# A change to a kernel

A Trainium2 kernel in raw Bass. Each change is traced through the code before it is run; then its result is given, and at the end why.

## The inputs

From the reference program:

~~~python
kernel_name = 'mk_adaln_d1_jaxref_r4_08ee38'
~~~

The reference program's inputs, by name, type and shape:

~~~text
L0_attn_x: float32 [4, 1024, 256]
L0_attn_wq: float32 [256, 256]
L0_attn_bq: float32 [256]
L0_attn_wk: float32 [256, 256]
L0_attn_bk: float32 [256]
L0_attn_wv: float32 [256, 256]
L0_attn_bv: float32 [256]
L0_attn_wg: float32 [256, 256]
L0_attn_bg: float32 [256]
L0_attn_wo: float32 [256, 256]
L0_attn_bo: float32 [256]
L0_attn_wd: float32 [16, 256]
L0_attn_bd: float32 [16]
L0_attn_gamma: float32 [256]
L0_attn_beta: float32 [256]
L0_ffn_norm_weight: float32 [256]
L0_ffn_router_w: float32 [8, 256]
L0_ffn_sw1: float32 [256, 1024]
L0_ffn_sb1: float32 [1024]
L0_ffn_sw2: float32 [1024, 256]
L0_ffn_sb2: float32 [256]
L0_ffn_ew1: float32 [8, 256, 1024]
L0_ffn_eb1: float32 [8, 1024]
L0_ffn_ew2: float32 [8, 1024, 256]
L0_ffn_eb2: float32 [8, 256]
L0_c: float32 [4, 256]
L0_wmod: float32 [256, 1536]
~~~

## The kernel

This version passes the check below. Parts that the changes do not touch are left out, as marked.

~~~python
from contextlib import ExitStack
import numpy as np
import concourse.bass as bass
from concourse import mybir
F32 = mybir.dt.float32
BF16 = mybir.dt.bfloat16
I32 = mybir.dt.int32
U32 = mybir.dt.uint32
ALU = mybir.AluOpType
ACT = mybir.ActivationFunctionType
AX = mybir.AxisListType
P = 128
B, T, E = 4, 1024, 256
H = 16
HD = E // H
NT = B * T // P
TB = T // P
KC = E // P
NE = 8
HID = 1024
HC = HID // P
# ... lines 22 to 39 left out
OPEN = 1
SLOTS = 2 * B * T + NE * P
NTILE = SLOTS // P
def constants():
# ... lines 44 to 51 left out
    ident = np.eye(P, dtype=f)
    relu = np.maximum(np.arange(P)[:, None] - np.arange(P)[None, :], 0).astype(f)
    before = (np.arange(P)[:, None] < np.arange(P)[None, :]).astype(f)
    same_head = (np.arange(P)[:, None] // HD == np.arange(P)[None, :] // HD).astype(f) / f(HD)
    hi, lo = (k // 8 * 8).astype(f), (k % 8).astype(f)
    one = np.ones(T, f)
    kext = (np.stack([one] + [hi] * 3 + [lo] * 3 + [one] * 3).view(np.uint32) >> 16).astype(np.uint16)
# ... lines 59 to 67 stand in the diff
    def __init__(self, eng, sem, alone=None):
        self.eng, self.sem, self.n, self.base, self.alone = eng, sem, 0, 0, alone
    def start(self, base):
        self.base, self.n = base, 0
# ... lines 72 to 75 left out
    def apart(self, ins):
        self.n += 1
        ins.then_inc(self.sem, 1)
        self.eng.wait_ge(self.sem, self.alone(self.eng, self.base + self.n))
def build(nc, a, out, dbg=None, upto=99):
    ctx = ExitStack()
    with ctx:
        def sb(name, shape, dt=F32):
            return ctx.enter_context(nc.sbuf_tensor(name, shape, dt))
        def sem(name):
            return ctx.enter_context(nc.semaphore(name))
        def dram(name, shape, dt=F32):
            return nc.dram_tensor(name, shape, dt).ap() if not dbg else nc.dram_tensor(name, shape, dt, kind="ExternalOutput").ap()
        qkS = dram("qkS", [B, 2, 3, E, T], BF16)
        qeS = dram("qeS", [B, H, N_EXT, T], BF16)
        vS = dram("vS", [B, P, TB, H * 32])
        gS = dram("gS", [B, E, T])
        oS = dram("oS", [B, E, T])
        ldS = dram("ldS", [B, H])
# ... lines 95 to 102 stand in the diff
        hib = [t[:, :] for t in bank]
        max_ps = hib[0:2]
        out_ps = hib[2:4]
        X = sb("X", [P, NT, E])
        W = sb("W", [P, NE, 2, 2048])
        ident = sb("ident", [P, P])
        ones = sb("ones", [P, P])
        relu_t = sb("relu_t", [P, P])
        head_avg = sb("head_avg", [P, P])
        wT = sb("wT", [P, 5, KC, E])
        rows = sb("rows", [P, 4, B, E])
# ... lines 114 to 124 left out
        def region(e, k, n, dt=F32):
            ap = W[:, :, :, :].rearrange("p e w x -> p (e w x)")[:, e * 4096 + k:e * 4096 + k + n]
            return ap if dt == F32 else ap.bitcast(dt)
# ... lines 128 to 158 left out
        misc = sb("misc", [P, 4, E])
        qrow = misc[0:H, :, :].rearrange("p k e -> p (k e)")
# ... lines 161 to 198 left out
        PR, MK, OH1, OH2, P2, MM, TOT, EXC, POS = (route(i) for i in range(9))
# ... lines 200 to 205 left out
        ntf = region(4, 2816, NE)
        nti = region(4, 2824, NE, I32)
        tinc = region(4, 2832, NE)
        tslot = region(4, 2840, NE)
        etf = region(4, 2848, 80)
# ... lines 211 to 228 stand in the diff
        Yt = [wT[:, 4, i, :] for i in range(2)]
# ... lines 230 to 237 stand in the diff
        s_wtr = sem("weights_transposed")
        s_wev = sem("weights_copied")
        s_ce = sem("c_exp")
        s_sc = sem("c_silu")
# ... lines 242 to 255 left out
        s_vev = sem("v_copied")
        s_gate = sem("gate_made")
        s_cosm = sem("rope_cos_part")
        s_rr = sem("roped")
# ... lines 260 to 262 left out
        s_p3 = sem("part3")
# ... lines 264 to 266 left out
        s_mean = sem("h_mean")
        s_z16 = sem("decay_logit")
        s_zb = sem("decay_z")
# ... lines 270 to 281 left out
        s_mc = sem("max_combined")
# ... lines 283 to 299 left out
        s_gt = sem("gated")
# ... lines 301 to 305 left out
        s_nst = sem("n_stored")
        s_ntr = sem("n_transposed")
        s_nT = sem("n_copied")
# ... lines 309 to 312 left out
        s_g2 = sem("shared_down")
        s_g2m = sem("shared_scaled")
        s_g2e = sem("shared_added")
        s_c3 = sem("front_a_chain")
        s_c3b = sem("front_b_chain")
# ... lines 318 to 336 stand in the diff
        s_xtr = sem("x_tile_transposed")
        s_xT = sem("x_tile_copied")
        s_u2 = sem("expert_up_half")
        s_hn = sem("hidden_copied")
        s_htr = sem("hidden_transposed")
        s_hr = sem("hidden_relu")
# ... lines 343 to 354 stand in the diff
            if not isinstance(count, int):
                if eng not in count_reg:
                    count_reg[eng] = eng.alloc_register(f"count{len(count_reg)}")
                eng.reg_add(count_reg[eng], count, 0)
                count = count_reg[eng]
            eng.wait_ge(s_ones, 1)
            return count
# ... lines 362 to 364 left out
        def _(sp):
            for opened in (s_ldo, s_pout, s_gout, s_vout, s_qeo, s_od[0], s_od[1], s_mrow):
                sp.nop().then_inc(opened, OPEN)
            def cst(dst, src):
                sp.dma_start(dst, src).then_inc(s_cst, 16)
# ... lines 370 to 397 left out
            with sp.Fori(0, B) as b:
                for c in range(4):
                    w, oc = c // 2, c % 2
                    sp.wait_ge(s_p3, OPEN + 4 * b + c + 1)
                    sp.dma_start(qkS[bass.ds(b, 1), w, :, P * oc:P * oc + P, :].rearrange("o k p t -> p (o k) t"),
                                 pb[:, c, :, :]).then_inc(s_pout, 16)
                sp.wait_ge(s_gate, OPEN + 4 * b + 4)
# ... lines 405 to 407 left out
                sp.wait_ge(s_vev, OPEN + 4 * b + 4)
# ... lines 409 to 413 left out
                for r0, r1, src in ((0, 3, 0), (3, 6, 0), (6, 9, 3)):
                    sp.dma_start(qeS[bass.ds(b, 1), :, r0:r1, :].rearrange("o h r t -> h (o r) t"),
                                 qeb[:, src:src + 3, :]).then_inc(s_qeo, 16)
            sp.wait_ge(s_ldo, OPEN + 16 * B)
            sp.dma_start(LDb[:, :], ldS.rearrange("b h -> (b h)").unsqueeze(0).broadcast_to([P, B * H])).then_inc(s_ldb, 16)
# ... lines 419 to 422 left out
            for i in range(4):
                for h in range(GH):
                    sp.dma_start(stackK[i][ROW_M:ROWS_FAR, h, :], a["c_kext"].bitcast(BF16)).then_inc(s_kx, 16)
            def load_stack(b, hg):
                for j in range(6):
                    for w, part, st in ((0, Q_PART[j], stackQ[hg]), (1, K_PART[j], stackK[hg])):
                        src = qkS[bass.ds(b, 1), w, part, 64 * hg:64 * hg + 64, :].rearrange("o (h d) t -> d (o h) t", d=HD)
# ... lines 430 to 472 left out
            def store_inverses(b0, b1, count):
                sp.dma_start(rS[b0:b1, :, :].rearrange("b h (q x) -> (h q) b x", x=P), sums[:, b0:b1, :]).then_inc(s_ro, 16)
                sp.wait_ge(s_ro, count)
            def load3(b):
                sp.dma_start(OT, oS[bass.ds(b, 1), :, :].rearrange("o (c p) t -> p (o c) t", p=P)).then_inc(s_ot, 16)
                for h in range(H):
                    sp.dma_start(RB[HD * (h % 8):HD * (h % 8) + HD, h // 8, :],
                                 rS[bass.ds(b, 1), h, :].broadcast_to([HD, T])).then_inc(s_rb, 16)
                sp.dma_start(GT, gS[bass.ds(b, 1), :, :].rearrange("o (c p) t -> p (o c) t", p=P)).then_inc(s_ot, 16)
            def guarded(b, last):
                for hg in range(HG):
# ... lines 484 to 489 left out
                    if last and hg == 3:
# ... lines 491 to 495 left out
                        sp.dma_start(sb2_row, a["L0_ffn_sb2"].unsqueeze(0).broadcast_to([P, E])).then_inc(s_sw, 16)
                        sp.dma_start(nw_row, a["L0_ffn_norm_weight"].unsqueeze(0).broadcast_to([P, E])).then_inc(s_sw, 16)
# ... lines 498 to 501 left out
            def body3(b, last):
# ... lines 503 to 506 left out
                sp.dma_start(nS[bass.ds(b * T, T), :].rearrange("(t p) e -> p t e", p=P), H2).then_inc(s_nst, 16)
# ... lines 508 to 511 left out
            sp.wait_ge(s_inv, 2)
            store_inverses(B - 1, B, 32)
            with sp.Fori(1, B - 1) as b:
                body3(b, False)
# ... lines 516 to 533 stand in the diff
                         a["L0_ffn_eb2"].rearrange("e o -> (e o)").unsqueeze(0).broadcast_to([P, NE * E])).then_inc(s_eb2, 16)
            sp.wait_ge(s_tix, 1)
            sp.wait_ge(s_nst, 16 * B)
            load_expert(4)
            load_expert(5)
# ... lines 539 to 552 stand in the diff
            g = nc.gpsimd
            for opened in (s_cosm, s_dec, s_qe):
                pool.nop().then_inc(opened, OPEN)
            chain = Chain(pool, s_pool, apart)
            g.memset(ones[:, :], 1.0).then_inc(s_ones, 1)
            pool.wait_ge(s_cst, 16 * build.n_cst)
            POOL_CH = 8
            with pool.Fori(0, B) as b:
                chain.start(b * POOL_CH)
                for c in range(4):
                    pool.wait_ge(s_qkev, 8 * b + 2 * c + 2)
                    if c:
                        pool.wait_ge(s_rr, OPEN + 4 * b + c)
# ... lines 566 to 572 left out
                pool.wait_ge(s_qeo, apart(pool, OPEN + 48 * b))
# ... lines 574 to 580 left out
                g.nop().then_inc(s_qe, 1)
# ... lines 582 to 596 left out
            def pool3(b):
                chain.start(POOL3 + 2 * b)
                bb = bass.ds(b, 1)
                if not isinstance(b, int):
                    pool.wait_ge(s_g2e, apart(pool, OPEN + 4 * b - 4))
                chain.apart(g.tensor_tensor(gabo, rows[:, 0, bb, :].rearrange("p o e -> p (o e)"), bo_row[:, :], ALU.mult))
                xb = X[:, bass.ds(b * TB, TB), :]
                g.tensor_tensor(xb, xb, gabo.unsqueeze(1).broadcast_to([P, TB, E]), ALU.add).then_inc(s_xbo, 1)
                pool.wait_ge(s_h2, b + 1)
                chain.apart(g.tensor_tensor(gbsb, rows[:, 3, bb, :].rearrange("p o e -> p (o e)"), sb2_row, ALU.mult))
                g.tensor_tensor(xb, xb, gbsb.unsqueeze(1).broadcast_to([P, TB, E]), ALU.add).then_inc(s_xsb, 1)
            POOL3 = B * POOL_CH
            pool.wait_ge(s_sw, 64)
# ... lines 610 to 653 stand in the diff
            for opened in (s_relu, s_hT):
                act.nop().then_inc(opened, OPEN)
            act.wait_ge(s_wev, 6)
            s.activation(cE, smallT[:, 48:56].rearrange("p (c b) -> p c b", c=KC), ACT.Exp, scale=-1.0).then_inc(s_ce, 1)
            act.wait_ge(s_var, 1)
            s.activation(tmpB[:, :], tmpA[:, :], ACT.Sqrt).then_inc(s_sq, 1)
            with act.Fori(0, B) as b:
                for half in range(2):
                    for fc in range(KC):
                        n = 2 * half + fc
                        act.wait_ge(s_tr, apart(act, OPEN + 4 * b + n + 1))
                        if n == 0:
                            act.wait_ge(s_proj, OPEN + 17 * b)
                            act.wait_ge(s_mean, apart(act, OPEN + b))
# ... lines 668 to 671 left out
                def part1(c):
                    act.wait_ge(s_rr, OPEN + 4 * b + c + 1)
                    if c == 0:
                        act.wait_ge(s_pout, OPEN + 64 * b)
                    s.copy(pb[:, c, 0, :], rope_r[:, c % 2, :]).then_inc(s_p1, 1)
                def part2(c):
                    act.wait_ge(s_r1, 4 * b + c + 1)
                    s.copy(pb[:, c, 1, :], rope_r[:, c % 2, :]).then_inc(s_p2, 1)
                for j in range(8):
# ... lines 681 to 683 left out
                    if j == 0:
                        act.wait_ge(s_rr, OPEN + 4 * b)
                        act.wait_ge(s_cosm, OPEN + 4 * b)
                    s.activation(qs[:, c, 512 * half:512 * half + 512], hib[j % 4], ACT.Identity,
                                 bias=fcol[:, 2 * w + oc:2 * w + oc + 1], scale=0.25 if w == 0 else 1.0).then_inc(s_qkev, 1)
# ... lines 689 to 693 left out
                for j in range(8, 12):
                    act.wait_ge(s_proj, OPEN + 17 * b + j + 1)
                    if j == 8:
                        act.wait_ge(s_gate, OPEN + 4 * b)
                    oc, half = (j - 8) // 2, j % 2
                    s.activation(ge[:, j - 8, :], hib[j % 4], ACT.Exp, bias=fcol[:, 6 + oc:7 + oc], scale=-1.0).then_inc(s_gexp, 1)
# ... lines 700 to 704 left out
                act.wait_ge(s_zb, OPEN + b + 1)
                s.activation(lt[:, 1:2], lt[:, 0:1], ACT.Exp, scale=-1.0).then_inc(s_e16, 1)
                act.wait_ge(s_pd, b + 1)
                s.activation(lt[:, 3:4], lt[:, 2:3], ACT.Exp, scale=-8.0 * LN2).then_inc(s_e16, 1)
# ... lines 709 to 713 left out
            def out_copy(gr, qh):
                act.wait_ge(s_pv, BLOCKS * gr + 8 * qh + 8 + 4)
                act.wait_ge(s_od[qh], OPEN + 128 * gr)
                s.copy(Os[qh], out_ps[qh]).then_inc(s_oev, 1)
            def act_slot(b, hg):
                gr = base_of(b) + hg
                for i in range(GH):
                    hcol = b * H + (GH * hg + i)
                    s.activation(Dec[hg % 2][:, i, :], relu_t[:, :], ACT.Exp, scale=LDb[:, bass.ds(hcol, 1)]).then_inc(s_dect, 1)
# ... lines 723 to 729 left out
            act.nop().then_inc(s_exp, 2)
            act.nop().then_inc(s_oev, 2)
            with act.Fori(0, B) as b:
                for hg in range(HG):
                    if hg < 2:
                        act.wait_ge(s_dec, apart(act, OPEN + 16 * base_of(b)))
                    else:
                        act.wait_ge(s_dec, apart(act, OPEN + 16 * (base_of(b) + hg - 1)))
                    act_slot(b, hg)
            def act_shared(b):
                for half in range(2):
                    for hc in range(HC):
                        n = HC * half + hc
                        act.wait_ge(s_g1, 16 * b + n + 1)
                        if hc == 0:
                            act.wait_ge(s_g2, OPEN + 4 * b + 2 * half)
                        s.activation(HT[:, hc, :], hib[n % 2], ACT.Relu, bias=sb1c[:, hc:hc + 1]).then_inc(s_relu, 1)
            def act3b(b):
                for n in range(4):
                    act.wait_ge(s_ntr, 4 * b + n + 1)
                    half, fc = n // 2, n % 2
                    s.copy(NTr[:, fc, 512 * half:512 * half + 512], low[n]).then_inc(s_nT, 1)
# ... lines 752 to 757 left out
            s.activation(PR.rearrange("p t e -> p (t e)"), LG[:, :, :].rearrange("p t e -> p (t e)"), ACT.Exp, scale=-1.0).then_inc(s_ex4, 1)
            act_shared(B - 1)
            def x_copy(i, it, u):
                act.wait_ge(s_xtr, OPEN + i + 1)
                if not (isinstance(i, int) and i < 2):
                    act.wait_ge(s_u2, 2 * i - 2)
                s.copy(XT[u % 2].rearrange("p c t -> p (c t)"), hib[2 + u % 2][:, 0:KC * P]).then_inc(s_xT, 1)
            def relu(i, u, e):
                act.wait_ge(s_htr, apart(act, i + 1))
                if not (isinstance(i, int) and i < 2):
                    act.wait_ge(s_d, apart(act, i - 1))
                for hc in range(HC):
                    s.activation(Ht[u % 2][:, hc, :], low[2 + hc // 4][:, P * (hc % 4):P * (hc % 4) + P], ACT.Relu,
                                 bias=smallT[:, bass.ds(e * HC + 56 + hc, 1)]).then_inc(s_hr, 1)
            def act5(it, first, last):
                for u in range(4):
                    i = 4 * it + u
                    e = act.value_load(ET[0:1, bass.ds(i, 1)], min_val=0, max_val=NE - 1)
                    if not last or u + 2 < 4:
                        x_copy(i + 2, it, u + 2)
                    relu(i, u, e)
            act.wait_ge(s_pos, 1)
            x_copy(0, 0, 0)
            x_copy(1, 0, 1)
            act5(0, True, False)
# ... lines 783 to 792 stand in the diff
            for i in range(5):
                dve.wait_ge(s_wtr, i + 1)
                v.tensor_copy(wT[:, i, :, :].rearrange("p c e -> p (c e)"), (low + hib)[i]).then_inc(s_wev, 1)
            dve.wait_ge(s_wtr, 6)
            v.tensor_copy(smallT[:, :], hib[1][:, 0:56 + NE * HC]).then_inc(s_wev, 1)
# ... lines 798 to 804 left out
            for c in range(KC):
                for b in range(B):
                    v.tensor_scalar(scB[:, c, b, :], ones[:, :], scT[:, c, b:b + 1], None, ALU.mult).then_inc(s_sc, 1)
# ... lines 808 to 811 left out
            for n in range(8):
                b, half = n // 2, n % 2
                dve.wait_ge(s_mod, n + 2)
                v.tensor_copy(rows[:, 2 * half:2 * half + 2, b, :], low[n % 4].rearrange("p (k e) -> p k e", k=2)).then_inc(s_modc, 1)
# ... lines 816 to 843 left out
            def batch(b, per):
                chain.start(base1 + b * per)
                for t in range(TB):
                    tt = b * TB + t
# ... lines 848 to 854 left out
                v.tensor_scalar(mean2[:, :], mean2[:, :], 1.0 / T, None, ALU.mult).then_inc(s_mean, 1)
                def rest2(c):
                    dve.wait_ge(s_p2, 4 * b + c + 1)
                    v.tensor_tensor(pb[:, c, 2, :], rope_r[:, c % 2, :], pb[:, c, 1, :], ALU.subtract).then_inc(s_p3, 1)
                for c in range(4):
                    dve.wait_ge(s_qkev, apart(dve, 8 * b + 2 * c + 2))
# ... lines 861 to 985 left out
            def tail(b):
# ... lines 987 to 989 left out
                for n in range(4):
# ... lines 991 to 995 left out
                    xx = X[:, bass.ds(b * TB + 2 * n, 2), :]
# ... lines 997 to 1008 left out
                dve.wait_ge(s_nst, 16 * b)
                dve.wait_ge(s_ntr, 4 * b)
# ... lines 1011 to 1034 left out
            def dve_shared(b, n0, n1):
                dve.wait_ge(s_xsb, b + 1)
                for n in range(n0, n1):
                    dve.wait_ge(s_g2, OPEN + 4 * b + n + 1)
                    u = U[:, n % 2, :].rearrange("p (t e) -> p t e", t=2)
                    v.tensor_tensor(u, hib[2 + n % 2].rearrange("p (t e) -> p t e", t=2),
                                    rows[:, 3, bass.ds(b, 1), :].broadcast_to([P, 2, E]), ALU.mult).then_inc(s_g2m, 1)
                    dve.wait_ge(s_g2m, OPEN + 4 * b + n + 1)
                    xx = X[:, bass.ds(b * TB + 2 * n, 2), :]
                    v.tensor_tensor(xx, xx, u, ALU.add).then_inc(s_g2e, 1)
            def dve3b(b):
                dve.wait_ge(s_lg, b + 1)
                v.tensor_copy(LG[:, bass.ds(b * TB, TB), :].rearrange("p t e -> p (t e)"), hib[3][:, 0:TB * NE]).then_inc(s_lgc, 1)
# ... lines 1048 to 1058 left out
            with dve.Fori(1, B - 1) as b:
                tail(b)
                dve_shared(b - 1, 0, 2)
                front_a(b + 1)
                dve_shared(b - 1, 2, 4)
                front_b(b + 1)
                dve3b(b)
            tail(B - 1)
# ... lines 1067 to 1073 stand in the diff
            c5(v.reciprocal(PR.rearrange(flat), PR.rearrange(flat)))
            src = PR
            for k, OH in ((0, OH1), (1, OH2)):
                m, ix = m12[:, k, :], i12[:, k, :]
                c5(v.tensor_reduce(m, src, AX.X, ALU.max))
                c5(v.tensor_tensor(MK, src, m.unsqueeze(2).broadcast_to([P, NT, NE]), ALU.is_equal))
                c5(v.tensor_tensor(MK, MK, eidx, ALU.mult))
                c5(v.tensor_reduce(ix, MK, AX.X, ALU.min))
                c5(v.tensor_tensor(OH, eidx, ix.unsqueeze(2).broadcast_to([P, NT, NE]), ALU.is_equal))
                if k == 0:
                    c5(v.scalar_tensor_tensor(P2.rearrange(flat), OH.rearrange(flat), -2.0, PR.rearrange(flat), ALU.mult, ALU.add))
                    src = P2
            v.tensor_tensor(MM.rearrange(flat), OH1.rearrange(flat), OH2.rearrange(flat), ALU.add).then_inc(s_m4, 1)
# ... lines 1087 to 1092 left out
            dve.wait_ge(s_pe4, 1)
# ... lines 1094 to 1099 left out
            c5(v.tensor_copy(ntf, nti))
            c5(v.tensor_tensor_scan(tinc, one32[:, 0:NE], ntf, 0.0, ALU.mult, ALU.add))
            c5(v.tensor_tensor(tslot, tinc, ntf, ALU.subtract))
            c5(v.tensor_scalar(tslot, tslot, float(P), None, ALU.mult))
            c5(v.tensor_tensor(EXC, EXC, tslot.unsqueeze(1).broadcast_to([P, NT, NE]), ALU.add))
            c5(v.tensor_tensor(POS.rearrange(flat), low[0][:, 0:NT * NE], EXC.rearrange(flat), ALU.add))
            for k, OH in ((0, OH1), (1, OH2)):
# ... lines 1107 to 1121 stand in the diff
                    if half == 0 and not (isinstance(i, int) and i < 2):
                        dve.wait_ge(s_htr, i - 1)
                    v.tensor_copy(Hn[u % 2][:, 512 * half:512 * half + 512], low[half]).then_inc(s_hn, 1)
            def result(i, it, u, e):
# ... lines 1126 to 1132 stand in the diff
                for u in range(4):
                    i = 4 * it + u
                    e = dve.value_load(ET[0:1, bass.ds(i, 1)], min_val=0, max_val=NE - 1)
                    if not last or u + 1 < 4:
                        hidden(i + 1, u + 1)
                    result(i, it, u, e)
            dve.wait_ge(s_pos, 1)
            dve.wait_ge(s_eb2, 16)
            hidden(0, 0)
            dve5(0, False)
# ... lines 1143 to 1162 stand in the diff
            for opened in (s_g2, s_xtr, s_tr, s_proj):
                pe.nop().then_inc(opened, OPEN)
            pe.wait_ge(s_cst, 16 * build.n_cst)
            banks = low + hib
# ... lines 1167 to 1190 left out
            def project(b, j):
                dst = hib[j % 4]
# ... lines 1193 to 1196 left out
                elif j < 16:
                    for k in range(2):
                        tt = 2 * (j - 12) + k
# ... lines 1200 to 1205 left out
            with pe.Fori(0, B) as b:
                for half in range(2):
                    for fc in range(KC):
                        n = 2 * half + fc
                        for k in range(4):
                            tt = 4 * half + k
                            pe.wait_ge(s_xh, TB * b + tt + 1)
# ... lines 1213 to 1216 left out
                for j in range(17):
                    if j == 0:
                        pe.wait_ge(s_hT, OPEN + 4 * b + 4)
                        pe.wait_ge(s_vev, OPEN + 4 * b)
                        pe.wait_ge(s_zb, OPEN + b)
# ... lines 1222 to 1225 left out
                    elif j == 16:
                        pe.wait_ge(s_vev, OPEN + 4 * b + 1)
                        pe.wait_ge(s_mean, OPEN + b + 1)
                    project(b, j)
            pe.wait_ge(s_hT, OPEN + 4 * B)
            pe.wait_ge(s_vev, OPEN + 4 * B)
            pe.wait_ge(s_zb, OPEN + B)
# ... lines 1233 to 1309 left out
            def pe3(b):
                pe.wait_ge(s_gt, b + 1)
                for n in range(4):
                    if n == 0:
                        pe.wait_ge(s_nT, 4 * b)
                    for k in range(2):
                        tt = 2 * n + k
# ... lines 1317 to 1323 stand in the diff
                    for hc in range(HC):
                        n = HC * half + hc
                        if n >= 2:
                            pe.wait_ge(s_relu, OPEN + 16 * b + n - 1)
                        else:
                            pe.wait_ge(s_relu, OPEN + 16 * b)
# ... lines 1330 to 1335 stand in the diff
                        if n == 0:
                            pe.wait_ge(s_g2m, OPEN + 4 * b)
                            pe.wait_ge(s_lgc, b + 1)
                        elif n >= 2:
                            pe.wait_ge(s_g2m, OPEN + 4 * b + n - 1)
                        for k in range(2):
                            for hc in range(HC):
# ... lines 1343 to 1348 stand in the diff
                for n in range(4):
                    half, fc = n // 2, n % 2
                    for k in range(4):
                        ins = t.transpose(low[n][:, P * k:P * k + P], H2[:, 4 * half + k, P * fc:P * fc + P], ident[:, :])
                    ins.then_inc(s_ntr, 1)
                pe.wait_ge(s_nT, 4 * b + 4)
                pe.wait_ge(s_g2m, OPEN + 4 * b)
# ... lines 1356 to 1365 left out
            with pe.Fori(1, B - 1) as b:
                pe3(b)
                pe_shared(b - 1)
                head_stats(b + 1)
                pe3b(b)
# ... lines 1371 to 1384 stand in the diff
                    pe.wait_ge(s_xT, i - 1)
                for c in range(KC):
                    ins = t.transpose(hib[2 + u % 2][:, P * c:P * c + P], Xg[u % 2][:, P * c:P * c + P], ident[:, :])
# ... lines 1388 to 1393 stand in the diff
                    else:
                        pe.wait_ge(s_hn, 2 * i + half - 1)
                    for c in range(KC):
                        ins = t.matmul(low[half], XT[u % 2][:, c, :], W[:, bass.ds(e, 1), 0, 1024 * c + 512 * half:1024 * c + 512 * half + 512].rearrange("p o x -> p (o x)"),
                                       start=c == 0, stop=c == KC - 1)
                    ins.then_inc(s_u2, 1)
            def hidden_turn(i, u):
                if isinstance(i, int) and i == 0:
                    pass
                else:
                    pe.wait_ge(s_hr, HC * i)
# ... lines 1405 to 1409 left out
            def down(i, u, e):
                if not (isinstance(i, int) and i < 2):
                    pe.wait_ge(s_y, i - 1)
                for hc in range(HC):
                    pe.wait_ge(s_hr, HC * i + hc + 1)
# ... lines 1415 to 1419 left out
            def pe5(it, last):
                e = [expert_of(4 * it + u) for u in range(4 if last else 5)]
                for u in range(4):
                    i = 4 * it + u
                    if not last or u + 2 < 4:
                        x_turn(i + 2, it + (u + 2) // 4, (u + 2) % 4)
                    hidden_turn(i, u)
                    if not last or u + 1 < 4:
# ... lines 1428 to 1440 stand in the diff
def names():
    return ["L0_attn_x", "L0_attn_wq", "L0_attn_bq", "L0_attn_wk", "L0_attn_bk", "L0_attn_wv", "L0_attn_bv",
            "L0_attn_wg", "L0_attn_bg", "L0_attn_wo", "L0_attn_bo", "L0_attn_wd", "L0_attn_bd", "L0_attn_gamma",
# ... lines 1444 to 1457 left out
~~~

## The check

Each version is built for the chip and then run in the instruction-level simulator with its race detector on. The run must end, and the outputs must be finite and agree with the reference within bounds. A version can fail by a data race, a semaphore race, a deadlock, NaN or inf, wrong values, a read of memory that it has not written, or a refusal by the build. The simulator fills memory that was never written with NaN and refuses most reads of bytes that still belong to an earlier tile.

## Change 1, to the kernel above

~~~diff
--- before.py
+++ after.py
@@ -59,9 +59,12 @@
     qrow = np.broadcast_to(k.astype(f), (H, T)).copy()
     eidx = np.broadcast_to(np.tile(np.arange(NE) - NE, NT).astype(f), (P, NT * NE)).copy()
     tile = np.broadcast_to(np.arange(NTILE).astype(f), (P, NTILE)).copy()
-    token = (np.arange(NT)[None, :] * P + np.arange(P)[:, None]).astype(np.int32)
+    lane = np.broadcast_to(np.arange(P).astype(f), (P, P)).copy()
+    place = np.broadcast_to((np.arange(2 * NT) + 1).astype(f), (P, 2 * NT)).copy()
+    part = np.arange(P).astype(f)[:, None].copy()
+    spare = (np.arange(NTILE)[None, :] * P + np.arange(P)[:, None] + P + 2 * B * T).astype(f)
     return {"c_cos": cos, "c_sin": np.ascontiguousarray(sin), "c_ident": ident, "c_relu": relu, "c_before": before,
-            "c_head": same_head, "c_kext": kext, "c_qrow": qrow, "c_token": token, "c_eidx": eidx, "c_tile": tile}
+            "c_head": same_head, "c_kext": kext, "c_qrow": qrow, "c_lane": lane, "c_place": place, "c_part": part, "c_spare": spare, "c_eidx": eidx, "c_tile": tile}
 def max_items(place):
     return min(NMAX, -(-NMAX * (place + 1) // PLACES))
 class Chain:
@@ -95,8 +98,7 @@
         sS = dram("sS", [B, H, T])
         rS = dram("rS", [B, H, T])
         nS = dram("nS", [B * T, E])
-        tokS = dram("tokS", [SLOTS, 1], I32)
-        yS = dram("yS", [SLOTS, E])
+        yS = dram("yS", [2 * B * T + SLOTS, E])
         bank = [ctx.enter_context(nc.psum_tensor(f"bank{i}", [P, 512], F32)) for i in range(4, 8)]
         score_ps = [ctx.enter_context(nc.psum_tensor(f"score{i}", [P, 2, 512], F32)) for i in range(2)]
         low = [score_ps[0][:, 0, :], score_ps[0][:, 1, :], score_ps[1][:, 0, :], score_ps[1][:, 1, :]]
@@ -211,18 +213,26 @@
         eidx = region(5, 0, 256).rearrange("p (t e) -> p t e", e=NE)
         before = region(5, 256, P)
         tile_no = region(5, 384, NTILE)
-        zero_t = region(5, 512, P, I32)
-        tokn = region(5, 640, P, I32)
-        tokf = region(5, 768, P)
+        lane = region(5, 1680, P)
+        place = region(5, 1808, 2 * NT).rearrange("p (k t) -> p k t", k=2)
+        part = region(5, 1872, 1)
+        spare = region(4, 3640, NTILE)
+        TC = 8
+        one_a = [region(5, 2048 + 512 * i, 512, BF16).rearrange("p (j x) -> p j x", j=TC) for i in range(4)]
+        one_b = [x.bitcast(BF16).rearrange("p (j v x) -> p j v x", j=TC, v=2) for x in
+                 (region(5, 512, 576), region(5, 1088, 576), misc[:, :, :].rearrange("p k e -> p (k e)")[:, 0:576],
+                  wT[:, 2:4, :, :].rearrange("p w c e -> p (w c e)")[:, 0:576])]
+        QF, RF = (region(4, 2960 + 64 * i, 64).rearrange("p (k t) -> p k t", k=2) for i in range(2))
+        POSI, QI, RI = (region(4, 3088 + 64 * i, 64, I32).rearrange("p (k t) -> p k t", k=2) for i in range(3))
+        unused, dest, token = (region(4, 3280 + NTILE * i, NTILE) for i in range(3))
+        sums4 = region(4, 3496, 2 * NTILE)
         st_words = st6[:, :, :].rearrange("p t s -> p (t s)")
         WG = mv1[:, :, :].rearrange("p t k -> p k t")
-        POSI = st_words[:, 72:136].bitcast(I32).rearrange("p (k t) -> p k t", k=2)
         ET = sb("ET", [P, 80], I32)
         TIX = st_words[:, 0:NTILE].bitcast(I32)
-        TK = sb("TK", [P, NT], I32)
+        DIX = st_words[:, NTILE:2 * NTILE].bitcast(I32)
         GI = sb("GI", [P, 4], I32)
-        SC = sb("SC", [P, 3, 4], I32)
-        PC = sb("PC", [P, 2, TB], I32)
+        DI = sb("DI", [P, 4], I32)
         Hn = [wT[:, 0:2, :, :].rearrange("p w c e -> p (w c e)"), csT[:, 1, :]]
         Ht = [wT[:, 2:4, :, :].rearrange("p w c e -> p (w c e)"), csT[:, 0, :]]
         Ht = [h.rearrange("p (c t) -> p c t", c=HC) for h in Ht]
@@ -230,8 +240,7 @@
         Xg = [misc[:, i, :] for i in range(2)]
         XT = [misc[:, 2 + i, :].rearrange("p (c t) -> p c t", c=KC) for i in range(2)]
         eb2r = rows[:, 0:2, :, :].rearrange("p k b e -> p (k b) e")
-        Yg = [[region(0, 256 * (2 * i + k), 256) for k in range(2)] for i in range(4)]
-        Vg = [region(1, 256 * i, 256) for i in range(4)]
+        Yb = [[region(2 * i + k, 0, 2048).rearrange("p (t e) -> p t e", t=TB) for k in range(2)] for i in range(2)]
         s_x = [sem(f"x_loaded{b}") for b in range(B)]
         s_cst = sem("constants_loaded")
         s_ones = sem("ones_set")
@@ -318,19 +327,17 @@
         s_c3c = sem("tail_chain")
         s_xsb = sem("x_plus_shared_bias")
         s_rc = sem("routing_tables_loaded")
-        s_wl = sem("expert_weights_loaded")
+        s_wl = [sem(f"expert_weights_loaded{e}") for e in range(NE)]
+        s_ready = sem("experts_ready")
         s_pe4 = sem("routing_counts")
         s_ex4 = sem("routing_exp")
-        s_z4 = sem("slot_table_zeroed")
-        s_zt = sem("zero_tile")
         s_m4 = sem("choice_made")
         s_pos = sem("positions_ready")
-        s_sc4 = sem("scatter_index_staged")
-        s_scat = sem("tokens_scattered")
-        s_tokl = sem("slot_tokens_loaded")
-        s_tokf = sem("slot_tokens_float")
-        s_tokt = sem("slot_tokens_transposed")
         s_tix = sem("slot_tokens_ready")
+        s_ob = sem("slot_marks")
+        s_tm = sem("slot_table_parts")
+        s_yl = [sem(f"results_loaded{i}") for i in range(2)]
+        s_w0 = sem("first_choice_weighted")
         s_eb2 = sem("expert_bias_loaded")
         s_gi = sem("gather_index_staged")
         s_gx = [sem(f"tokens_gathered{i}") for i in range(2)]
@@ -343,12 +350,10 @@
         s_d = sem("expert_down")
         s_y = sem("y_copied")
         s_yo = [sem(f"y_stored{i}") for i in range(2)]
-        s_pc = sem("combine_index_staged")
-        s_yg = [sem(f"y_gathered{i}") for i in range(4)]
-        s_v1 = sem("combined")
         s_fin = sem("x_final")
         s_out = sem("x_stored")
         s_c5 = sem("dve_chain5")
+        s_c6 = sem("dve_chain6")
         block = ctx.enter_context(nc.Block())
         count_reg = {}
         def apart(eng, count):
@@ -516,18 +521,17 @@
             body3(B - 1, True)
             def load_expert(e):
                 for k, src in ((0, a["L0_ffn_ew1"][e].rearrange("(c p) h -> p c h", p=P)), (1, a["L0_ffn_ew2"][e].rearrange("(c p) o -> p c o", p=P))):
-                    sp.dma_start(W[:, e, k, :].rearrange("p (c h) -> p c h", c=src.shape[1]), src).then_inc(s_wl, 16)
+                    sp.dma_start(W[:, e, k, :].rearrange("p (c h) -> p c h", c=src.shape[1]), src).then_inc(s_wl[e], 16)
             sp.wait_ge(s_gt, B)
             sp.dma_start(region(5, 0, 256), a["c_eidx"]).then_inc(s_rc, 16)
             sp.dma_start(before, a["c_before"]).then_inc(s_rc, 16)
             sp.dma_start(tile_no, a["c_tile"]).then_inc(s_rc, 16)
-            sp.dma_start(TK[:, :], a["c_token"]).then_inc(s_rc, 16)
+            sp.dma_start(lane, a["c_lane"]).then_inc(s_rc, 16)
+            sp.dma_start(place.rearrange("p k t -> p (k t)"), a["c_place"]).then_inc(s_rc, 16)
+            sp.dma_start(part, a["c_part"]).then_inc(s_rc, 16)
+            sp.dma_start(spare, a["c_spare"]).then_inc(s_rc, 16)
             for e in range(4):
                 load_expert(e)
-            sp.wait_ge(s_zt, 1)
-            sp.dma_start(tokS.rearrange("(i p) o -> i (p o)", p=P), zero_t[0:NTILE, :]).then_inc(s_z4, 16)
-            sp.wait_ge(s_scat, 16 * 2 * NT)
-            sp.dma_start(tokn[0:NTILE, :], tokS.rearrange("(i p) o -> i (p o)", p=P)).then_inc(s_tokl, 16)
             sp.wait_ge(s_xsb, B)
             sp.wait_ge(s_woev, 4 * B)
             sp.dma_start(eb2r.rearrange("p e o -> p (e o)"),
@@ -539,14 +543,18 @@
             sp.wait_ge(s_g2, OPEN + 4 * B)
             load_expert(6)
             load_expert(7)
-            with sp.Fori(0, NTILE // 4) as it:
-                for u in range(4):
-                    sp.wait_ge(s_y, 4 * it + u + 1)
-                    sp.dma_start(yS[bass.ds(it * (4 * P) + u * P, P), :], Yt[u % 2]).then_inc(s_yo[u % 2], 16)
-            with sp.Fori(0, B) as b:
-                sp.wait_ge(s_fin, TB * b + TB)
-                sp.dma_start(out[bass.ds(b, 1), :, :].rearrange("o (t p) e -> p (o t) e", p=P),
-                             X[:, bass.ds(b * TB, TB), :]).then_inc(s_out, 16)
+            for i in range(2):
+                sp.wait_ge(s_yo[i], 16 * NTILE // 2)
+            def load_results(b):
+                for k in range(2):
+                    sp.dma_start(Yb[b % 2][k], yS[(k * B + b) * T:(k * B + b) * T + T, :].rearrange("(t p) e -> p t e", p=P)).then_inc(s_yl[b % 2], 16)
+            load_results(0)
+            load_results(1)
+            for b in range(B):
+                sp.wait_ge(s_fin, b + 1)
+                sp.dma_start(out[b].rearrange("(t p) e -> p t e", p=P), X[:, TB * b:TB * b + TB, :]).then_inc(s_out, 16)
+                if b + 2 < B:
+                    load_results(b + 2)
             sp.wait_ge(s_out, 16 * B)
         @block.gpsimd
         def _(pool):
@@ -610,44 +618,46 @@
             pool3(0)
             with pool.Fori(1, B) as b:
                 pool3(b)
-            pool.wait_ge(s_gt, B)
-            g.memset(zero_t, 0).then_inc(s_zt, 1)
-            pool.wait_ge(s_z4, 16)
-            pool.wait_ge(s_rc, 64)
-            pool.wait_ge(s_pos, 1)
-            with pool.Fori(0, NT // 4) as it:
-                g.tensor_copy(SC[:, 0:2, :], POSI[:, :, bass.ds(it * 4, 4)]).then_inc(s_sc4, 1)
-                g.tensor_copy(SC[:, 2, :], TK[:, bass.ds(it * 4, 4)]).then_inc(s_sc4, 1)
-                pool.wait_ge(s_sc4, apart(pool, 2 * it + 2))
+            def stage_indices(dst, src, tile, count):
+                g.tensor_copy(dst[:, :], src[:, bass.ds(tile, 4)]).then_inc(s_gi, 1)
+                pool.wait_ge(s_gi, apart(pool, count) if not isinstance(count, int) else count)
+            def gather(u):
+                g.indirect_dma_start(out=Xg[u % 2], out_offset=None, in_=nS[:, :],
+                                     in_offset=bass.IndirectOffsetOnAxis(ap=GI[:, u:u + 1].bitcast(U32), axis=0)).then_inc(s_gx[u % 2], 16)
+            def scatter(u):
+                g.indirect_dma_start(out=yS[:, :], out_offset=bass.IndirectOffsetOnAxis(ap=DI[:, u:u + 1].bitcast(U32), axis=0),
+                                     in_=Yt[u % 2], in_offset=None).then_inc(s_yo[u % 2], 16)
+            def relay(e):
+                pool.wait_ge(s_wl[e], 32)
+                pool.nop().then_inc(s_ready, 1)
+            pool.wait_ge(s_tix, 1)
+            stage_indices(GI, TIX, 0, 1)
+            gather(0)
+            gather(1)
+            for e in range(NE):
+                relay(e)
+            for u in (2, 3):
+                pool.wait_ge(s_xtr, OPEN + u - 1)
+                gather(u)
+            def pool5(it, last):
+                pool.wait_ge(s_xtr, OPEN + 4 * it + 4)
+                if not last:
+                    stage_indices(GI, TIX, 4 * it + 4, 2 * it + 2)
+                    stage_indices(DI, DIX, 4 * it, 2 * it + 3)
+                else:
+                    stage_indices(DI, DIX, 4 * it, 2 * it + 2)
                 for u in range(4):
-                    for k in range(2):
-                        g.indirect_dma_start(out=tokS[:, :], out_offset=bass.IndirectOffsetOnAxis(ap=SC[:, k, u:u + 1].bitcast(U32), axis=0),
-                                             in_=SC[:, 2, u:u + 1], in_offset=None).then_inc(s_scat, 16)
-                pool.wait_ge(s_scat, 128 * it + 128)
-            pool.wait_ge(s_tix, 1)
-            pool.wait_ge(s_nst, 16 * B)
-            pool.wait_ge(s_g2, OPEN + 4 * B)
-            with pool.Fori(0, NTILE // 4) as it:
-                pool.wait_ge(s_xtr, OPEN + 4 * it)
-                g.tensor_copy(GI[:, :], TIX[:, bass.ds(it * 4, 4)]).then_inc(s_gi, 1)
-                pool.wait_ge(s_gi, apart(pool, it + 1))
-                for u in range(4):
-                    if u >= 2:
-                        pool.wait_ge(s_xtr, apart(pool, OPEN + 4 * it + u - 1))
-                    g.indirect_dma_start(out=Xg[u % 2], out_offset=None, in_=nS[:, :],
-                                         in_offset=bass.IndirectOffsetOnAxis(ap=GI[:, u:u + 1].bitcast(U32), axis=0)).then_inc(s_gx[u % 2], 16)
-            for i in range(2):
-                pool.wait_ge(s_yo[i], 16 * NTILE // 2)
-            with pool.Fori(0, B) as b:
-                pool.wait_ge(s_v1, OPEN + TB * b)
-                g.tensor_copy(PC[:, :, :], POSI[:, :, bass.ds(b * TB, TB)]).then_inc(s_pc, 1)
-                pool.wait_ge(s_pc, apart(pool, b + 1))
-                for t in range(TB):
-                    if t >= 4:
-                        pool.wait_ge(s_v1, apart(pool, OPEN + TB * b + t - 3))
-                    for k in range(2):
-                        g.indirect_dma_start(out=Yg[t % 4][k], out_offset=None, in_=yS[:, :],
-                                             in_offset=bass.IndirectOffsetOnAxis(ap=PC[:, k, t:t + 1].bitcast(U32), axis=0)).then_inc(s_yg[t % 4], 16)
+                    if not last:
+                        if u >= 2:
+                            pool.wait_ge(s_xtr, apart(pool, OPEN + 4 * it + 3 + u))
+                        gather(u)
+                    pool.wait_ge(s_y, apart(pool, 4 * it + u + 1))
+                    scatter(u)
+                for i in range(2):
+                    pool.wait_ge(s_yo[i], 32 * it + 32)
+            with pool.Fori(0, NTILE // 4 - 1) as it:
+                pool5(it, False)
+            pool5(NTILE // 4 - 1, True)
         @block.scalar
         def _(act):
             s = nc.scalar
@@ -783,10 +793,16 @@
             with act.Fori(1, NTILE // 4 - 1) as it:
                 act5(it, False, False)
             act5(NTILE // 4 - 1, False, True)
+            with act.Fori(0, B // 2) as ib:
+                for j in range(2):
+                    act.wait_ge(s_yl[j], apart(act, 32 * ib + 32))
+                    for t in range(TB):
+                        ins = s.activation(Yb[j][0][:, t, :], Yb[j][0][:, t, :], ACT.Identity, scale=WG[:, 0, bass.ds(2 * TB * ib + TB * j + t, 1)])
+                    ins.then_inc(s_w0, 1)
         @block.vector
         def _(dve):
             v = nc.vector
-            for opened in (s_p3, s_gate, s_vev, s_rr, s_g2e, s_v1, s_mean, s_zb, s_g2m, s_mc):
+            for opened in (s_p3, s_gate, s_vev, s_rr, s_g2e, s_mean, s_zb, s_g2m, s_mc):
                 dve.nop().then_inc(opened, OPEN)
             chain = Chain(dve, s_dve)
             dve.wait_ge(s_cst, 16 * build.n_cst)
@@ -1067,7 +1083,7 @@
             dve_shared(B - 2, 0, 4)
             dve3b(B - 1)
             c5 = Chain(dve, s_c5)
-            dve.wait_ge(s_rc, 64)
+            dve.wait_ge(s_rc, 112)
             dve.wait_ge(s_ex4, 1)
             flat = "p t e -> p (t e)"
             c5(v.tensor_scalar(PR.rearrange(flat), PR.rearrange(flat), 1.0, None, ALU.add))
@@ -1107,15 +1123,44 @@
                 c5(v.tensor_tensor(MK, OH, POS, ALU.mult))
                 c5(v.tensor_reduce(pf[:, k, :], MK, AX.X, ALU.add))
             c5(v.tensor_copy(POSI, pf))
+            c5(v.tensor_scalar(QI, POSI, 7, None, ALU.arith_shift_right))
+            c5(v.tensor_scalar(RI, POSI, P - 1, None, ALU.bitwise_and))
+            c5(v.tensor_copy(QF, QI))
+            c5(v.tensor_copy(RF, RI))
             c5(v.tensor_scalar(etf[:, 0:NTILE], tile_no, tinc[:, 0:1], None, ALU.is_ge))
             for e in range(1, NE - 1):
                 c5(v.scalar_tensor_tensor(etf[:, 0:NTILE], tile_no, tinc[:, e:e + 1], etf[:, 0:NTILE], ALU.is_ge, ALU.add))
             v.tensor_copy(ET[:, 0:NTILE], etf[:, 0:NTILE]).then_inc(s_pos, 1)
-            dve_shared(B - 1, 0, 4)
-            dve.wait_ge(s_tokl, 16)
-            v.tensor_copy(tokf[0:NTILE, :], tokn[0:NTILE, :]).then_inc(s_tokf, 1)
-            dve.wait_ge(s_tokt, 1)
-            v.tensor_copy(TIX, low[2][:, 0:NTILE]).then_inc(s_tix, 1)
+            def slot_marks(c):
+                k, t0 = c * TC // NT, c * TC % NT
+                if c >= 4:
+                    dve.wait_ge(s_tm, c - 3)
+                ob = one_b[c % 4]
+                c5(v.tensor_tensor(one_a[c % 4], lane.unsqueeze(1).broadcast_to([P, TC, P]),
+                                   RF[:, k, t0:t0 + TC].unsqueeze(2).broadcast_to([P, TC, P]), ALU.is_equal))
+                c5(v.tensor_tensor(ob[:, :, 1, :], tile_no.unsqueeze(1).broadcast_to([P, TC, NTILE]),
+                                   QF[:, k, t0:t0 + TC].unsqueeze(2).broadcast_to([P, TC, NTILE]), ALU.is_equal))
+                c5(v.tensor_scalar(ob[:, :, 0, :], ob[:, :, 1, :], part[:, 0:1], None, ALU.mult))
+                v.tensor_tensor(ob[:, :, 1, :], ob[:, :, 1, :], place[:, k, t0:t0 + TC].unsqueeze(2).broadcast_to([P, TC, NTILE]), ALU.mult).then_inc(s_ob, 1)
+            dve.wait_ge(s_nst, 16 * B)
+            dve.wait_ge(s_ntr, 4 * B)
+            dve.wait_ge(s_xsb, B)
+            slot_marks(0)
+            slot_marks(1)
+            dve_shared(B - 1, 0, 2)
+            for c in range(2, 2 * NT // TC):
+                slot_marks(c)
+            dve.wait_ge(s_tm, 2 * NT // TC)
+            c5(v.tensor_copy(sums4, low[2][:, 0:2 * NTILE]))
+            c5(v.scalar_tensor_tensor(dest, sums4[:, NTILE:2 * NTILE], float(P), sums4[:, 0:NTILE], ALU.mult, ALU.add))
+            c5(v.scalar_tensor_tensor(unused, sums4[:, NTILE:2 * NTILE], 0.5, spare, ALU.is_lt, ALU.mult))
+            c5(v.tensor_scalar(token, dest, float(-P), 0.0, ALU.add, ALU.max))
+            c5(v.scalar_tensor_tensor(dest, dest, float(-P), unused, ALU.add, ALU.add))
+            c5(v.tensor_copy(DIX, dest))
+            c5(v.tensor_scalar(unused, token, float(B * T), float(-B * T), ALU.is_ge, ALU.mult))
+            c5(v.tensor_tensor(token, token, unused, ALU.add))
+            v.tensor_copy(TIX, token).then_inc(s_tix, 1)
+            dve_shared(B - 1, 2, 4)
             def hidden(i, u):
                 for half in range(2):
                     dve.wait_ge(s_u2, 2 * i + half + 1)
@@ -1126,7 +1171,7 @@
                 dve.wait_ge(s_d, i + 1)
                 if u >= 2:
                     dve.wait_ge(s_yo[u % 2], 32 * it + 16)
-                else:
+                elif not isinstance(it, int) or it > 0:
                     dve.wait_ge(s_yo[u % 2], 32 * it)
                 v.tensor_tensor(Yt[u % 2], hib[u % 2][:, 0:E], eb2r[:, bass.ds(e, 1), :].rearrange("p o e -> p (o e)"), ALU.add).then_inc(s_y, 1)
             def dve5(it, last):
@@ -1143,20 +1188,18 @@
             with dve.Fori(1, NTILE // 4 - 1) as it:
                 dve5(it, False)
             dve5(NTILE // 4 - 1, True)
-            base6 = c5.n
-            with dve.Fori(0, B) as b:
-                c5.start(base6 + b * 2 * TB)
-                for t in range(TB):
-                    tt = b * TB + t
-                    y0, y1, vv = Yg[t % 4][0], Yg[t % 4][1], Vg[t % 4]
-                    dve.wait_ge(s_yg[t % 4], 64 * b + (64 if t >= 4 else 32))
-                    c5(v.tensor_scalar(vv, y0, WG[:, 0, bass.ds(tt, 1)], None, ALU.mult))
-                    ins = v.scalar_tensor_tensor(vv, y1, WG[:, 1, bass.ds(tt, 1)], vv, ALU.mult, ALU.add)
-                    ins.then_inc(s_v1, 1)
-                    dve.wait_ge(s_v1, OPEN + TB * b + t + 1)
-                    c5(v.tensor_tensor(vv, vv, rows[:, 3, bass.ds(b, 1), :].rearrange("p o e -> p (o e)"), ALU.mult))
-                    xx = X[:, bass.ds(tt, 1), :].rearrange("p o e -> p (o e)")
-                    v.tensor_tensor(xx, xx, vv, ALU.add).then_inc(s_fin, 1)
+            with dve.Fori(0, B // 2) as ib:
+                for j in range(2):
+                    y0, y1 = Yb[j]
+                    dve.wait_ge(s_w0, 2 * ib + j + 1)
+                    for t in range(TB):
+                        ins = v.scalar_tensor_tensor(y1[:, t, :], y1[:, t, :], WG[:, 1, bass.ds(2 * TB * ib + TB * j + t, 1)], y0[:, t, :], ALU.mult, ALU.add)
+                    ins.then_inc(s_c6, 1)
+                    dve.wait_ge(s_c6, 4 * ib + 2 * j + 1)
+                    v.tensor_tensor(y1, y1, rows[:, 3, bass.ds(2 * ib + j, 1), :].broadcast_to([P, TB, E]), ALU.mult).then_inc(s_c6, 1)
+                    dve.wait_ge(s_c6, 4 * ib + 2 * j + 2)
+                    xx = X[:, bass.ds(2 * TB * ib + TB * j, TB), :]
+                    v.tensor_tensor(xx, xx, y1, ALU.add).then_inc(s_fin, 1)
         @block.tensor
         def _(pe):
             t = nc.tensor
@@ -1317,7 +1360,7 @@
                         for c in range(KC):
                             ins = t.matmul(low[n][:, E * k:E * k + E], OT[:, c, P * tt:P * tt + P], wT[:, 4, c, :], start=c == 0, stop=c == KC - 1)
                     ins.then_inc(s_wo, 1)
-            def pe_shared(b):
+            def pe_shared(b, between=lambda place: None):
                 pe.wait_ge(s_sw, 64)
                 pe.wait_ge(s_gst, b + 2 if not isinstance(b, int) else B)
                 for half in range(2):
@@ -1330,6 +1373,7 @@
                         for c in range(KC):
                             ins = t.matmul(hib[n % 2], sw1[:, c, P * hc:P * hc + P], NTr[:, c, 512 * half:512 * half + 512], start=c == 0, stop=c == KC - 1)
                         ins.then_inc(s_g1, 1)
+                        between(n)
                     pe.wait_ge(s_relu, OPEN + 16 * b + 8 * half + 8)
                     for m in range(2):
                         n = 2 * half + m
@@ -1343,6 +1387,7 @@
                                 ins = t.matmul(hib[2 + n % 2][:, E * k:E * k + E], HT[:, hc, P * (2 * m + k):P * (2 * m + k) + P], sw2[:, hc, :],
                                                start=hc == 0, stop=hc == HC - 1)
                         ins.then_inc(s_g2, 1)
+                        between(2 * HC + n)
             def pe3b(b):
                 pe.wait_ge(s_n, b + 1)
                 pe.wait_ge(s_woev, 4 * b + 4)
@@ -1371,14 +1416,24 @@
             pe3(B - 1)
             pe_shared(B - 2)
             pe3b(B - 1)
-            pe.wait_ge(s_m4, 1)
-            pe.wait_ge(s_nT, 4 * B)
-            mm = MM.rearrange("p t e -> p (t e)")
-            t.matmul(low[0][:, 0:NT * NE], before, mm, start=True, stop=True)
-            t.matmul(low[1][:, 0:NT * NE], ones[:, :], mm, start=True, stop=True).then_inc(s_pe4, 1)
-            pe_shared(B - 1)
-            pe.wait_ge(s_tokf, 1)
-            t.transpose(low[2][:, 0:NTILE], tokf[0:NTILE, :], ident[0:NTILE, 0:NTILE]).then_inc(s_tokt, 1)
+            def counts():
+                pe.wait_ge(s_m4, 1)
+                pe.wait_ge(s_nT, 4 * B)
+                mm = MM.rearrange("p t e -> p (t e)")
+                t.matmul(low[0][:, 0:NT * NE], before, mm, start=True, stop=True)
+                t.matmul(low[1][:, 0:NT * NE], ones[:, :], mm, start=True, stop=True).then_inc(s_pe4, 1)
+            def slot_table(c):
+                pe.wait_ge(s_ob, c + 1)
+                for j in range(TC):
+                    ins = t.matmul(low[2][:, 0:2 * NTILE], one_a[c % 4][:, j, :], one_b[c % 4][:, j, :, :].rearrange("p v x -> p (v x)"),
+                                   start=c == 0 and j == 0, stop=c == 2 * NT // TC - 1 and j == TC - 1)
+                ins.then_inc(s_tm, 1)
+            def routing(place):
+                if place == HC - 1:
+                    counts()
+                for c in {2 * HC + 1: (0, 1), HC + 5: (2, 3), 2 * HC + 2: (4, 5, 6, 7)}.get(place, ()):
+                    slot_table(c)
+            pe_shared(B - 1, routing)
             def x_turn(i, it, u):
                 pe.wait_ge(s_gx[u % 2], 32 * it + (16 if u % 4 < 2 else 32))
                 if not (isinstance(i, int) and i < 2):
@@ -1388,6 +1443,8 @@
                 ins.then_inc(s_xtr, 1)
             def up(i, u, e):
                 pe.wait_ge(s_xT, i + 1)
+                if isinstance(i, int) and i < 5:
+                    pe.wait_ge(s_ready, e + 1)
                 for half in range(2):
                     if isinstance(i, int) and i == 0:
                         pass
@@ -1428,13 +1485,13 @@
                         up(i + 1, u + 1, e[u + 1])
                     down(i, u, e[u])
             pe.wait_ge(s_pos, 1)
-            pe.wait_ge(s_wl, 32 * NE)
             pe.wait_ge(s_g2e, OPEN + 4 * B)
             pe.wait_ge(s_tix, 1)
             x_turn(0, 0, 0)
             x_turn(1, 0, 1)
             up(0, 0, expert_of(0))
             pe5(0, False)
+            pe.wait_ge(s_ready, NE)
             with pe.Fori(1, NTILE // 4 - 1) as it:
                 pe5(it, False)
             pe5(NTILE // 4 - 1, True)
~~~

### Trace

1. Hunks in order.
- Constants: `c_token` gives way to `c_lane`, `c_place`, `c_part`, `c_spare`.
- DRAM: `tokS` goes; `yS` grows to 8192 + 9216 rows.
- Views: `lane`, `place`, `part`, `spare`, `one_a`, `one_b`, `QF`..`RI`, `unused`, `dest`, `token`, `sums4`, `DIX`, `DI`, `Yb`; `POSI` moves to region 4.
- Semaphores: `s_wl` per expert; new `s_ready`, `s_ob`, `s_tm`, `s_yl`, `s_w0`, `s_c6`.
- SP: seven `s_rc` loads; the `yS` store loop goes; `load_results` and unrolled output stores arrive.
- Pool: zeroing and token scatter go; gathers, `relay`, scatters of `Yt` through `DI`.
- ACT: scales `Yb[j][0]` in place.
- DVE: `s_rc` 112, index split, `slot_marks`, `DIX`/`TIX`, a changed `result` wait, a new combine.
- PE: `between` hooks, `counts`, `slot_table` into `low[2]`, `s_ready` waits.

2. Layout. NT = 32, NTILE = 9216/128 = 72. Region 5: `one_b[0..1]` 512–1664, `lane` 1680–1808, `place` to 1872, `part` 1872, `one_a` 2048–4096. Region 4: `etf` ends at 2928, `QF`/`RF` 2960–3088, `POSI`/`QI`/`RI` to 3280, `unused`/`dest`/`token` to 3496, `sums4` to 3640, `spare` to 3712. `one_b` needs 8·2·72 = 1152 bf16 = 576 words. The definitions of `route`, `m12` and `pf` are left out. The printed ranges are disjoint. `s_rc` totals 7·16 = 112, matching the wait.

3. Are the marks exact? `place` is at most 64 and `part` at most 127, so both are exact in bf16. One token-choice owns each slot, so each sum has one nonzero term. `dest` = 128·(k·32+t+1) + p − 128 = k·4096 + token, which is the row that `load_results` reads at `(k * B + b) * T`. An unused slot gets −128 + `spare` = 8192 + 128·tile + p, at most 17407 of 17408 rows and unique per slot. Its `token` is clamped to 0. The values hold.

4. PE and DVE interleave. PE visits places 0–7, 16, 17, 8–15, 18, 19.
- Place 7 runs `counts()`, which needs `s_m4`; DVE posts it before waiting on `s_pe4`.
- Place 17 runs tables 0 and 1 (`s_ob` 1, 2), which DVE posts before `dve_shared(B - 1, 0, 2)`.
- That call needs `s_g2` n=0,1, posted before place 17.
- Place 13 runs tables 2 and 3. Down n=2 needs `s_g2m` OPEN+13, already posted.
- Place 18 runs tables 4–7; marks 4–7 wait on `s_tm` 1..4.
- Down n=3 needs OPEN+14, posted in the same DVE call.

No cycle forms. `low[2]` was last read by `act3b`, and `counts()` waits `s_nT, 4 * B` ahead of the `start=True` matmul. DVE reads it after `s_tm` 8.

5. `one_b[2]` in `misc` and `one_b[3]` in `wT[:, 2:4]` are written after `s_nst` 64 and `s_ntr` 16. Some of their earlier users sit in left-out lines. The later writers `Xg`, `XT[0]` and `Ht[0]` follow `s_tix`, which follows `s_tm` 8.

6. The removed Pool waits were `s_nst` 16B and `s_g2` OPEN+4B. The first is replaced by DVE's `dve.wait_ge(s_nst, 16 * B)` ahead of `s_tix`. For the second: `s_tix` now follows only PE's place 18, and down n=3 (reading `HT` and `sw2`) may still run when gathers 0 and 1 write `misc[:, 0:2]`. The definitions of `HT` and `sw2` are left out. However, `one_b[2]` already overwrites `misc` during that phase, and SP holds experts 6 and 7 on `s_g2`; the printed lines show no overlap.

7. Can different increments meet the `s_gx` waits? Gathers 0 and 1 go first. Gather 2 waits `s_xtr` OPEN+1, so transpose 0 has consumed count 16 before another DMA joins that semaphore. In trip it=0, `s_xtr` OPEN+4 precedes restaging `GI` and the gathers of tiles 4 and 5. Tile 6 waits OPEN+5 and tile 7 waits OPEN+6, the transposes of tiles 4 and 5. Each slot has one DMA in flight. `s_gi` counts run 1, then 2 and 3, and trip 16 gives 34 and 35. The last trip asks 2·17+2 = 36, which matches.

8. Does `relay` deadlock? Pool blocks on `s_wl[7]` before gather 2. Experts 4 and 5 need `s_tix`, and 6 and 7 need `s_g2` OPEN+16. Neither needs Pool. `up` with i = 0..4 waits `s_ready` e+1, and `relay` posts in expert order, so count e+1 covers expert e. `pe.wait_ge(s_ready, NE)` covers the loop. Here `e` comes from `expert_of`, whose body is left out, so `e + 1` is a register count on PE.

9. Does the steady loop cycle between Pool and PE? PE order per i is x_turn(i+2), hidden_turn(i), up(i+1), down(i). In trip 0, Pool waits x_turn(3), which PE issues at i=1 before down(1), and gathers 4 and 5 straddle `s_y` 1. Scatter 1 needs `s_y` 2 from down(1), independent of later gathers. Gather 6 needs x_turn(4) at i=2, which needs gather 4, already issued. Scatter 2 needs `result(2)`, which waits `s_yo[0]` 16 from scatter 0. Gather 7 needs x_turn(5) at i=3, after down(2), which waits `s_y` 1. The trip ends on `s_yo` 32, which also guards restaging `DI`. Scatter 2 follows `s_y` 3, hence the wait for 16, so that count is unambiguous. The final count is 32·18 = 576 = 16·72/2.

10. Overwriting regions 4 and 5 with experts. SP waits `s_tix` 1, posted by DVE after its chained reads of `sums4`, `dest` and `token`, and after `s_tm` 8. `TIX` and `DIX` live in `st6` (144 words; the old code used up to 136, and the size is left out). `dve_shared(B - 1, 2, 4)` now runs after `s_tix` and writes `U`, which is defined in left-out lines. If `U` lay in regions 4, 5 or `misc`, nothing printed would order it; the printed lines do not settle this.

11. Combine. `Yb` covers experts 0–3's first matrices. SP loads after both `s_yo` reach 576, which follows every down matmul and therefore every `up`. ACT waits `s_yl[j]` 32, then 64. The second load follows `s_fin` b+1, which follows `s_w0`, so the counts are distinct and the buffer is free. DVE's `s_c6` waits of 1,2,3,4 and then 5..8 match. ACT reads `WG` after `s_pos`, the chain's later instruction. `rows[:, 3]` is untouched by `eb2r`. In the last `result` change, the skipped wait was for 0; `Yt` aliases `wT[:, 4]`, long since read before `s_wo`.

12. Legality. The shift and AND work on int32 in and out. The matmul operands are both bf16, N=144, with fp32 PSUM output. `sums4` is a single PSUM read. New semaphores number about six net.

13. Weighing. No fault follows from the printed lines. The open risks are the aliases of `U`, `HT` and `st6`, and the register wait on `s_ready`. The riskiest new access is the reuse of `one_a`/`one_b` under PE reads, closed by `dve.wait_ge(s_tm, c - 3)`. The version is forecast to pass.

Verdict before the run: it passes the check (chance of passing: 62 in 100).

### Result

The version passed the check.

## Why change 1 passed

A near version failed with a data race:

~~~text
RaceCondition: Single-core race (core 0)
WRITE(yS) without proper synchronization with prior op WRITE(yS) that updates y_stored0 to 560, but this WRITE only waited on y_stored0 >= 544. Both are SDMA packets (numbered per (queue, engine) ring, over the whole run, in the order their producers registered them): prior is packet #140 on SWDGE queue 0 (qPoolDynamic) engine 0; current is packet #141 on SWDGE queue 0 (qPoolDynamic) engine 0: same ring (engine 0), but no packet from #140 up to (not including) #141 carries DMB or WB, and a bit on the later packet itself orders nothing before it. Remedy: DMB or WB on the earlier packet (or one  [cut]
[cut]
~~~

From that version to this one (the hunks that bear on the fault; 3 others are left out):

~~~diff
--- before.py
+++ after.py
@@ -62,7 +62,8 @@
     lane = np.broadcast_to(np.arange(P).astype(f), (P, P)).copy()
     place = np.broadcast_to((np.arange(2 * NT) + 1).astype(f), (P, 2 * NT)).copy()
-    part = np.stack([np.arange(P), np.arange(P) + P + 2 * B * T], axis=1).astype(f)
+    part = np.arange(P).astype(f)[:, None].copy()
+    spare = (np.arange(NTILE)[None, :] * P + np.arange(P)[:, None] + P + 2 * B * T).astype(f)
     return {"c_cos": cos, "c_sin": np.ascontiguousarray(sin), "c_ident": ident, "c_relu": relu, "c_before": before,
-            "c_head": same_head, "c_kext": kext, "c_qrow": qrow, "c_lane": lane, "c_place": place, "c_part": part, "c_eidx": eidx, "c_tile": tile}
+            "c_head": same_head, "c_kext": kext, "c_qrow": qrow, "c_lane": lane, "c_place": place, "c_part": part, "c_spare": spare, "c_eidx": eidx, "c_tile": tile}
 def max_items(place):
     return min(NMAX, -(-NMAX * (place + 1) // PLACES))
@@ -98,5 +99,5 @@
         rS = dram("rS", [B, H, T])
         nS = dram("nS", [B * T, E])
-        yS = dram("yS", [2 * B * T + P, E])
+        yS = dram("yS", [2 * B * T + SLOTS, E])
         bank = [ctx.enter_context(nc.psum_tensor(f"bank{i}", [P, 512], F32)) for i in range(4, 8)]
         score_ps = [ctx.enter_context(nc.psum_tensor(f"score{i}", [P, 2, 512], F32)) for i in range(2)]
@@ -1151,5 +1154,5 @@
             c5(v.tensor_copy(sums4, low[2][:, 0:2 * NTILE]))
             c5(v.scalar_tensor_tensor(dest, sums4[:, NTILE:2 * NTILE], float(P), sums4[:, 0:NTILE], ALU.mult, ALU.add))
-            c5(v.tensor_scalar(unused, sums4[:, NTILE:2 * NTILE], 0.5, part[:, 1:2], ALU.is_lt, ALU.mult))
+            c5(v.scalar_tensor_tensor(unused, sums4[:, NTILE:2 * NTILE], 0.5, spare, ALU.is_lt, ALU.mult))
             c5(v.tensor_scalar(token, dest, float(-P), 0.0, ALU.add, ALU.max))
             c5(v.scalar_tensor_tensor(dest, dest, float(-P), unused, ALU.add, ALU.add))
~~~

The fragile place is `scatter(u)`. Neighbouring scatters count on different semaphores, `s_yo[u % 2]`. Pool's wait before each one, `s_y` at `4 * it + u + 1`, orders it only behind the scatter two tiles back. Two scatters into `yS` can therefore be in flight together. The Trainium skill's page "DMA: Bandwidth & Descriptors" states that DMAs on one engine and queue are not ordered, and that a later one can finish its write first. The message says the same of packets #140 and #141. Their destination rows must therefore differ.

Used slots own row 4096·k + token. In the near version an unused slot took `part[:, 1:2]`, which gives row 8192 + p for every tile, in a `yS` of `2 * B * T + P` rows. `y_stored0` reaches 560 = 35·16 with the scatter of tile 68. The later write had seen only 544 = 32·17, the closing wait of trip 16, so it is likely tile 69. Both tiles likely held unused slots in the same partitions.

Here `unused` is formed from `spare`, giving row 8192 + 128·tile + p, at most 17407 of the 17408 rows of `2 * B * T + SLOTS`. No two slots share a row, whatever the routing. The chip is not run.

The trace in hindsight. Step 3 decided it with "unique per slot", though it treated this as a question of values. Step 9 never asked whether neighbouring scatters overlap, and step 13 named the `one_a`/`one_b` reuse as riskiest instead.

Step 6, "The removed Pool waits were `s_nst` 16B and `s_g2`", is false as a full list: waits on `s_gt`, `s_z4`, `s_rc`, `s_pos`, `s_sc4`, `s_scat`, `s_v1` and `s_pc` also went. Step 12, "about six net", is false: 14 semaphores are added and 13 removed, net one.

Steps 2, 5, 6, 8 and 10 rested on left-out lines. The run settles, for the simulator only, the aliases of `U`, `HT`, `sw2` and `st6`, and the wait on `s_ready`.

To carry over. When plain stores become indirect scatters on alternating semaphores, find which scatters can be in flight together and check that their destination rows differ, the dump rows of padding slots included.
